# A change to a kernel

A Trainium2 kernel in raw Bass. Each change is traced through the code before it is run; then its result is given, and at the end why.

## The inputs

The reference program's inputs, by name, type and shape:

~~~text
x: float32 [12500, 64]
src: int32 [212500]
dst: int32 [212500]
edge_attr_64: float32 [212500, 64]
edge_weight1: float32 [212500, 1]
L0_gnn_conv1_Wl: float32 [64, 64]
L0_gnn_conv1_bl: float32 [64]
L0_gnn_conv1_Wr: float32 [64, 64]
L0_gnn_mlp_W1: float32 [64, 64]
L0_gnn_mlp_b1: float32 [64]
L0_gnn_mlp_W2: float32 [64, 64]
L0_gnn_mlp_b2: float32 [64]
L0_gnn_conv2_Wl: float32 [64, 64]
L0_gnn_conv2_bl: float32 [64]
L0_gnn_conv2_Wr: float32 [64, 64]
L1_gnn_u: float32 [16, 64]
L1_gnn_W1: float32 [128, 64]
L1_gnn_b1: float32 [64]
L1_gnn_g1: float32 [64]
L1_gnn_be1: float32 [64]
L1_gnn_W2: float32 [128, 64]
L1_gnn_b2: float32 [64]
L1_gnn_g2: float32 [64]
L1_gnn_be2: float32 [64]
L2_gnn_weight: float32 [64, 64]
L2_gnn_h_bias: float32 [64]
L3_gnn_W: float32 [64, 64]
L3_gnn_b: float32 [64]
~~~

## The kernel

This version passes the check below. Parts that the changes do not touch are left out, as marked.

~~~python
import concourse.bass as bass
from concourse import mybir
from contextlib import ExitStack
P = 128
N = 12500
E = 212500
H = 64
NT = -(-N // P)
NP = NT * P
C = 13
GROUPS = -(-E // (P * C))
ITERS = GROUPS // 2
# ... lines 13 to 15 left out
TB = 7
NB = NT // TB
BN = TB * P
HB = BN // 2
DITERS = NB // 2
# ... lines 21 to 34 left out
EARLY = NB - 1
BW = TB * P // 4
assert BEFORE % 2 == 0 and EARLY % 2 == 1 and BEFORE + EACH * (EARLY - 1) + EACH - 1 == GROUPS and NB == 2 * TB
# ... lines 38 to 41 left out
assert GROUPS == P and NB * TB == NT and NB % 2 == 0 and COARSE * FINE * SPAN == P * FC
# ... lines 43 to 45 left out
def gnn_program(nc, x_rows, x_feat, src_idx, dst_idx, src_flat, dst_flat, att, edge_feat, consts, valid, weights,
                cols, rows, out):
    f32, i32 = mybir.dt.float32, mybir.dt.int32
    f16, f8, u8, u16 = mybir.dt.float16, mybir.dt.float8e4, mybir.dt.uint8, mybir.dt.uint16
    ALU, ACT, AX = mybir.AluOpType, mybir.ActivationFunctionType, mybir.AxisListType
    V, S, T = nc.vector, nc.scalar, nc.tensor
    ctx = ExitStack()
    with ctx:
        def sb(name, shape, dt=f32):
            return ctx.enter_context(nc.sbuf_tensor(name, shape, dt))
        def sem(name):
            return ctx.enter_context(nc.semaphore(name))
        def sems(name, n=2):
            return [sem(f"{name}{i}") for i in range(n)]
# ... lines 60 to 78 left out
        area = sb("area", [P, 2 * BN + 2 * BN + 6 * TB * H + 2 * C * H])
        accum = area[:, 4 * BN + 6 * TB * H:].rearrange("p (s c f) -> p s c f", s=2, f=H)
        cst = sb("cst", [P, 2, P])
        ident, iota0 = cst[:, 0, :], cst[:, 1, :]
# ... lines 83 to 100 left out
        stats = sb("stats", [H, 2 * NB, 6])
        sta = area[:, 0:2 * BN].rearrange("p (s n) -> p s n", s=2)
        stb = area[:, 2 * BN:4 * BN].rearrange("p (s n) -> p s n", s=2)
        nod = area[:, 4 * BN:4 * BN + 6 * TB * H].rearrange("p (s a t f) -> p s a t f", s=2, a=3, f=H)
        ln = sb("ln", [P, 2, 3, TB])
        eft = sta
        ebuf = stb[:, :, 0:C * H].rearrange("p s (c f) -> p s c f", f=H)
        emsg = area[:, 4 * BN:4 * BN + 6 * TB * H].rearrange("p (s n) -> p s n", s=2)[:, :, 0:C * H]\
# ... lines 109 to 121 left out
        pair_oh = [area[:, u * PW:(u + 1) * PW].bitcast(f16).rearrange("p (g w k) -> p g w k", g=BT // BESIDE, k=BESIDE)
# ... lines 123 to 125 left out
        rest = area[:, 2 * PW:]
# ... lines 127 to 131 left out
        assert 2 * PW + 9 * P + 3 * P // 2 + P <= area.shape[1]
        lkv_t = sb("lkv_t", [P, 2, 3, P], f16)
        wxy = sb("wxy", [P, 4, H])
        thr = sb("thr", [P, BATCHES])
        found = sb("found", [P, 3, BATCHES])
        cell_i = sb("cell_i", [P, 2, BATCHES], i32)
        head_cmp = area[:, 0:BATCHES * COARSE].rearrange("p (b c) -> p b c", c=COARSE)
        dst_w = area[0:COARSE, BATCHES * COARSE:BATCHES * COARSE + FINE * SPAN].bitcast(i32)
        fine_f = area[0:COARSE, BATCHES * COARSE + FINE * SPAN:BATCHES * COARSE + FINE * SPAN + FINE].bitcast(i32)
        fine_s = area[:, 0:BATCHES * FINE].bitcast(i32).rearrange("p (b c) -> p b c", c=FINE)
        fine_cmp = area[:, BATCHES * FINE:2 * BATCHES * FINE].rearrange("p (b c) -> p b c", c=FINE)
        iota4 = sb("iota4", [P, PAIR, BESIDE], f16)
        caught = sb("caught", [P, BATCHES])
        deg_r = sb("deg_r", [P, NT])
        rmean = sb("rmean", [P, NT])
        by_mean = sb("by_mean", [P, 2, NT])
        top = sb("top", [P, 2])
# ... lines 149 to 154 stand in the diff
        parts = [t[:, 0:NT * H].bitcast(f16).rearrange("p (t a f) -> p t a f", a=2, f=H) for t in (wide, feat)]
        eps = sb("eps", [P, 1])
        msg_oh = [flat_of(oneh)[:, s * C * W // 4:(s + 1) * C * W // 4] for s in range(RING)]
        msg_hi, msg_lo = [[flat_of(gath)[:, (2 * a + h) * C * H // 2:(2 * a + h + 1) * C * H // 2].bitcast(f16)
                           .rearrange("p (c f) -> p c f", f=H) for h in range(2)] for a in range(2)]
        values_in = [t[:, h, 0:C * H].rearrange("p (c f) -> p c f", f=H) for t in (stb, sta) for h in range(2)]
        def onehots_of(t, kind=f8):
            return t.bitcast(kind).rearrange("p (c w) -> p c w", w=W)
# ... lines 163 to 168 stand in the diff
        need = sb("need", [1, EARLY, EACH])
        reach = sb("reach", [1, GROUPS - BEFORE])
        chk_n = sb("chk_n", [1, 2])
        banks = ctx.enter_context(nc.psum_tensor("banks", [P, 8, 512], f32))
        bank = [banks[:, i, :] for i in range(8)]
        window = [bank[7 * h][:, 0:W] for h in range(2)]
        iota_p = bank[3][:, 0:W]
        shift_p = bank[5][:, 0:H]
        iota_e = bank[6][:, 0:W]
        msg_p = [banks[:, 1 + 2 * h:3 + 2 * h, :].rearrange("p b n -> p (b n)")[:, 0:C * H]
                 .rearrange("p (c f) -> p c f", f=H) for h in range(2)]
        s_dst, s_par, s_att, s_xf, s_deg = sem("dst_in"), sem("params_in"), sem("att_in"), sem("xfeat_in"), sem("deg_moved")
        s_set = sem("constants_set")
        s_lim = sem("setup_steps")
        s_win = sem("windows_known")
        s_gate = sem("gate")
        s_pre = sem("pass_prepared")
        s_shift = sem("windows_shifted")
        s_pass = sem("pass_done")
        s_table = sem("table_stored")
        s_weighed = sem("onehots_placed")
        def hold(eng, s, value):
            eng.wait_ge(s, value)
            eng.sem_inc(s_gate, 1)
        class Pass:
            def __init__(self, name, gathers=True, sums=True):
# ... lines 195 to 198 left out
                self.onehot = sem(f"{name}_onehot")
                self.summed = sem(f"{name}_summed")
                self.added = sem(f"{name}_added")
# ... lines 202 to 206 left out
        s_emm = sem("edge_product")
        s_eh = sem("edge_act")
        s_esq = sem("edge_squared")
        s_eacc = sems("edge_accumulated")
        s_est = sems("edge_stored")
        s_hl, s_mul = sems("act_loaded", RING), sem("act_scaled")
        s_mad, s_msg = sem("act_shifted"), sem("message")
        s_oh, s_hi, s_lo = sems("message_onehots_moved", RING), sem("message_high"), sem("message_low")
        s_fold = sem("residual_steps")
        s_mean, s_zmean = sem("mean_steps"), sem("z_means")
        b_half, b_heads, b_res = sem("b_x_halves_in"), sem("b_lists_in"), sem("b_rows_in")
        b_find, b_fine, b_tab = sem("b_search_steps"), sem("b_fine_heads_in"), sem("b_fine_table")
        b_raw = sems("b_spans_in")
        b_pre, b_turn, b_ready = sem("b_fields"), sem("b_turned"), sem("b_fields_by_edge")
        b_oh, b_mm, b_ev = sem("b_onehot_steps"), sem("b_products"), sem("b_counts")
        b_st = sems("b_stored")
        b_sum, b_kept = sem("b_conv1_sums"), sem("b_conv1_kept")
        x_mm, x_ev, x_top, y_top = sem("x_products"), sem("x_kept"), sem("x_scale_steps"), sem("y_scale_steps")
        s_ok_in, s_ok = sem("counts_check_steps"), sem("counts_checked")
        h_in = [sems(f"h_slot{u}_half_in") for u in range(2)]
        h_mm, h_red, h_dve = sems("h_product", 3), sems("h_summed", 1), sems("h_steps", 1)
        s_mean_e = sem("edge_sums")
# ... lines 229 to 234 stand in the diff
            def __init__(self, name, steps, stores=True, of=None):
                self.steps = steps
                self.turn = sems(f"{name}_turn") if of is None else of.turn
                if stores:
                    self.stored = sems(f"{name}_stored") if of is None else of.stored
            def wait(self, eng, i, h, step):
                eng.wait_ge(self.turn[h], i * self.steps + step)
                if eng is nc.scalar or eng is nc.gpsimd:
                    eng.sem_inc(s_gate, 1)
        def done(ins, d, h):
            ins.then_inc(d.turn[h], 1)
        d_conv1, d_z, d_l1, d_l2 = (Turns("d_conv1", 7), Turns("d_z", 3, stores=False), Turns("d_l1", 15),
                                    Turns("d_l2", 13))
        d_mlp, d_dense = Turns("d_mlp", 11, stores=False), Turns("d_dense", 20)
        d_conv2 = Turns("d_conv2", 18, of=d_dense)
# ... lines 250 to 273 left out
        def gather(pool, p, n_win, windows, table, used, before, to=gath):
            first = before[0] * n_win + before[1]
            with pool.Fori(0, windows) as w:
                with pool.Fori(0, ITERS // 2) as j:
                    for v in range(2):
                        for h in range(2):
# ... lines 280 to 282 left out
                            for c in range(C):
                                pool.indirect_dma_start(
                                    out=to[:, h, c, 0:H], out_offset=None, in_=table[:, :],
                                    in_offset=bass.IndirectOffsetOnAxis(ap=idx[:, slot, c:c + 1], axis=0),
                                ).then_inc(p.rows_in[h], 16)
        def sum_groups(pe, p, n_win, rows_of, rows_are_in, width=H):
            pe.sem_inc(p.summed, RING)
# ... lines 290 to 304 left out
        def add_windows(dve, p, n_win, before, width=H, weigh=False, scale=None):
# ... lines 306 to 309 left out
            dve.sem_inc(p.added, 2)
# ... lines 311 to 358 left out
            dve.sem_inc(s_pass, 1)
        def blk(t, lo, hi, b, half=None):
            if half is None:
                return t[lo:hi, bass.ds(b * BN, BN)]
            return t[lo:hi, bass.ds(b * BN + half * HB, HB)]
# ... lines 364 to 373 left out
        def nodes(h, j):
            return nb(h, j)[:, 0:TB * H].rearrange("p (t f) -> p t f", t=TB)
        def halves(t, h, lo, hi):
            return [t[lo:hi, h, j * HB:(j + 1) * HB] for j in range(2)]
        def turns(eng, d, steps, place=lambda step: step, period=None):
# ... lines 379 to 383 left out
            def run(i, parts):
                for _, h, back, step, work in sorted(parts, key=lambda part: part[:2]):
                    d.wait(eng, i - back, h, step)
                    ins = work(2 * (i - back) + h, h)
                    if ins is None:
                        eng.sem_inc(d.turn[h], 1)
# ... lines 390 to 395 left out
        def open_turns(pe, d):
            for h in range(2):
                pe.sem_inc(d.turn[h], 1)
        def store(sp, d, table):
            for h in range(2):
                sp.sem_inc(d.stored[h], 16)
            with sp.Fori(0, DITERS) as i:
                for h in range(2):
                    hold(sp, d.turn[h], (i + 1) * d.steps + 1)
                    sp.dma_start(table[bass.ds((2 * i + h) * BN, BN), :].rearrange("(t p) f -> p t f", p=P),
# ... lines 406 to 408 left out
            sp.sem_inc(s_table, 1)
        def stored(eng, d, i_block, h):
            hold(eng, d.stored[h], 16 * ((i_block - h) // 2) + 16)
        def feat_by_node(b, h):
            for t in range(TB):
                last = T.matmul(nb(h, 0)[:, t * H:(t + 1) * H], sta[0:H, h, t * P:(t + 1) * P], ident[0:H, 0:H],
                                start=True, stop=True)
            return last
        def node_by_feat(src):
            def work(b, h):
                for t in range(TB):
                    j, at = divmod(t, 4)
                    last = T.matmul(nb(h, 1 + j)[H:P, at * P:(at + 1) * P], nod[:, h, src, t, :], ident,
# ... lines 422 to 424 left out
        def take_feat(b, h):
            S.copy(sta[H:P, h, 0:4 * P], nb(h, 1)[H:P, 0:4 * P])
            return S.copy(sta[H:P, h, 4 * P:BN], nb(h, 2)[H:P, 0:3 * P])
        def times_w(w):
            def work(b, h):
                for t in range(TB):
                    last = T.matmul(nb(h, 3)[:, t * H:(t + 1) * H], sta[H:P, h, t * P:(t + 1) * P], wts[H:P, w, :],
# ... lines 432 to 434 left out
        def sums_to_sta(b, h):
            return S.copy(sta[0:H, h, :], blk(feat, 0, H, b))
# ... lines 437 to 441 left out
        def ln_square(b, h):
            return S.activation(nod[:, h, 2, :, :], nod[:, h, 1, :, :], ACT.Square)
        def ln_var(b, h):
            return V.tensor_reduce(ln[:, h, 1, :], nod[:, h, 2, :, :], AX.X, ALU.add)
        def ln_std(b, h):
            return S.activation(ln[:, h, 1, :], ln[:, h, 1, :], ACT.Sqrt, bias=eps[:, :], scale=1.0 / H)
        def ln_rstd(b, h):
            return V.reciprocal(ln[:, h, 1, :], ln[:, h, 1, :])
        def ln_scale(to):
            def work(b, h):
                return V.tensor_tensor(nod[:, h, to, :, :], nod[:, h, 1, :, :], over_features(ln[:, h, 1, :]),
                                       ALU.mult)
            return work
        def keep_resid(b, h):
            return S.copy(tiles(resid, b), nod[:, h, 1, :, :])
# ... lines 457 to 460 left out
        def add_resid(b, h, j=0):
            return V.tensor_tensor(nod[:, h, 1, :, :], nodes(h, j), tiles(resid, b), ALU.add)
# ... lines 463 to 476 left out
        def two_banks(h, j):
            return banks[:, 4 * h + j:4 * h + j + 2, :].rearrange("p b n -> p (b n)")[:, 0:BN]
        def hi_lo(h, j):
            return two_banks(h, j).rearrange("p (t a f) -> p t a f", a=2, f=H)
# ... lines 481 to 490 left out
        def scale_pe(pe, w, s):
            pe.wait_ge(s, 1)
            T.matmul(bank[7][0:1, 0:P], top[:, w:w + 1], ident, start=True, stop=True).then_inc(s, 1)
            pe.wait_ge(s, 5)
            T.matmul(bank[7][:, P:P + 2], ones[0:1, :], scale[0:1, w, :], start=True, stop=True).then_inc(s, 1)
        def high_act(act, w, to, src, s):
            act.wait_ge(s, 7)
            S.activation(to, src, ACT.Identity, scale=scale[:, w, 0:1]).then_inc(s, 1)
        def low_dve(dve, w, to, src, high, s):
            dve.wait_ge(s, 8)
            V.scalar_tensor_tensor(to, src, scale[:, w, 0:1], high, ALU.mult, ALU.subtract).then_inc(s, 1)
# ... lines 502 to 507 left out
        def search_pool(pool):
# ... lines 509 to 515 left out
            for b in range(BATCHES):
                wait(pool, b_pre, 11 * (b - 1))
                for q, flat in enumerate((src_flat, dst_flat)):
# ... lines 519 to 522 left out
        def coarse_dve(dve):
# ... lines 524 to 528 left out
            V.tensor_scalar(iota_w[0:COARSE, 0, 0:COARSE], ident[0:COARSE, 0:COARSE], found[0:COARSE, 0, 0:1], None,
# ... lines 530 to 600 left out
        def build_pe(pe):
            def turn(b):
                pe.wait_ge(b_pre, 11 * (b + 1))
                wait(pe, b_ready, b)
                for q in range(3):
                    last = T.matmul(bank[6][:, q * P:(q + 1) * P], lkv[:, q, :], ident_h[:, 0, :], start=True, stop=True)
# ... lines 607 to 619 left out
            def sums(j, k, g):
# ... lines 621 to 625 left out
                for s in range((g - 1) * NT // (GRP - 1), g * NT // (GRP - 1)):
                    last = T.matmul(bank[4 + u][:, 0:2 * H + 1], slab[u].bitcast(f8)[:, s * P:(s + 1) * P],
# ... lines 628 to 639 left out
        def build_act(act):
            def ready(b, u):
                act.wait_ge(b_turn, b + 1)
                S.copy(lkv_t[:, u, :, :].rearrange("p q e -> p (q e)"), bank[6][:, 0:3 * P]).then_inc(b_ready, 1)
            ready(0, 0)
            def slot(j, k, i):
                if there(j):
# ... lines 647 to 649 left out
                    for g in range(GRP):
                        act.wait_ge(b_mm, GRP * j + g + 1)
                        to = slab[u].bitcast(u16).rearrange("p (s n) -> p s n", s=NT)[:, :, 8 * g:8 * (g + 1)]
                        S.copy(to.rearrange("p s (b d) -> p b s d", d=2),
# ... lines 654 to 681 left out
        def product(pe, k, i, u, to, of, end):
            for half in range(2):
                hold(pe, h_in[u][half], 16 * (k * TITERS + i + 1))
                for t in range(half * NT // 2, (half + 1) * NT // 2):
                    last = T.matmul(to, tile_in[u].bitcast(f8)[:, t * P:(t + 1) * P],
# ... lines 687 to 690 left out
        def times_counts(pe, k, src):
            with pe.Fori(0, TITERS) as i:
                for u in range(2):
                    hold(pe, h_red[k - 1], 2 * i + u + 1)
                    to = bank[u][:, 0:2 * H]
                    T.matmul(to, ident_h[:, 1, :], parts[src][:, bass.ds(2 * i + u, 1), :, :]
                             .rearrange("p t a f -> p (t a f)"), start=True, stop=False)
                    product(pe, k, i, u, to, parts[src], False)
            if k < 2:
                pe.wait_ge(h_mm[k], 4 * TITERS + 4)
                pe.sem_inc(h_mm[k + 1], 4)
        def hop_dve(dve, k, to):
            dve.sem_inc(h_red[k - 1], 2)
            per = 4
            with dve.Fori(0, TITERS) as i:
                for u in range(2):
# ... lines 707 to 712 left out
                    dve.sem_inc(h_red[k - 1], 1)
# ... lines 714 to 716 left out
                    def part(a):
                        return parts[to][:, at, a, :].rearrange("p t f -> p (t f)")
                    V.tensor_copy(part(0), nod[:, u, 1, 0, :]).then_inc(h_dve[k - 1], 1)
                    hold(dve, h_dve[k - 1], b + 3)
                    V.tensor_tensor(part(1), nod[:, u, 1, 0, :], part(0), ALU.subtract).then_inc(h_dve[k - 1], 1)
        def parts_of(k, a):
            return parts[k][:, :, a, :]
        L2_STEPS = 20
        PARTS_AT = {2: (0, 1), 3: (2, 3), 4: (4, 5), 5: (6, 7), 6: (8, 9, 10), 7: (11, 12, 13)}
        def l2_steps(eng, b, steps):
            for step, work in steps:
                hold(eng, l_turn, L2_STEPS * b + step)
                work(b, 1).then_inc(l_turn, 1)
        def part_load(act, b, j):
            n = NB * b + j
# ... lines 732 to 737 stand in the diff
            return lambda b, h: V.tensor_tensor(block_rows[:, k % 2, :, 1, :], nod[:, h, 0, :, :],
                                                block_rows[:, k % 2, :, 0, :], ALU.subtract)
        def keep_block(k):
            return lambda b, h: S.copy(parts[0][:, bass.ds(b * TB, TB), :, :], block_rows[:, k % 2, :, :, :])
        def some_by_feat(lo, hi):
            def work(b, h):
                for t in range(lo, hi):
                    last = T.matmul(nb(h, 0)[H:P, (t - lo) * P:(t - lo + 1) * P], nod[:, h, 1, t, :], ident,
                                    start=True, stop=True)
                return last
            return work
        def take_some(lo, hi):
            return lambda b, h: S.copy(sta[H:P, h, lo * P:hi * P], nb(h, 0)[H:P, 0:(hi - lo) * P])
        def times_last_w(b, h):
            for t in range(TB):
                last = T.matmul(nb(h, 0)[:, t * H:(t + 1) * H], sta[H:P, h, t * P:(t + 1) * P], wts[H:P, W_L3, :],
                                start=True, stop=True)
            return last
        def early_act(act, b, k, groups):
            part_load(act, b, 0)
            part_load(act, b, 1)
# ... lines 759 to 785 stand in the diff
            pe.wait_ge(p_att.rows_in[h], 16 * C * (k + 1))
            for c in range(C):
                last = T.matmul(window[h][0:H, :], near[:, h, c, :], oneh[:, h, c, :], start=(c == 0), stop=(c == C - 1))
            last.then_inc(p_att.summed, 1)
# ... lines 790 to 795 stand in the diff
            pe.wait_ge(s_w3, 3)
            def step(b, k, st):
                if st == 0:
# ... lines 799 to 806 stand in the diff
            with pe.Fori(0, EARLY // 2) as i:
                for s in range(2 * EACH):
                    att_group(pe, BEFORE + 2 * EACH * i + s, BEFORE // 2 + EACH * i + s // 2, s % 2)
                    step(2 * i + s // EACH, s // EACH, s % EACH)
            for s in range(EACH - 1):
                q = BEFORE + EACH * (EARLY - 1) + s
                att_group(pe, q, q // 2, q % 2)
                step(EARLY - 1, EARLY - 1, s)
            pe.wait_ge(p_att.summed, GROUPS + RING)
            pe.sem_inc(h_mm[1], 1)
            for st in range(2):
                step(EARLY, EARLY, st)
            for j in range(NB):
                part_product(pe, EARLY, EARLY, j, last_block=True)
# ... lines 821 to 826 stand in the diff
            V.memset(feat[0:H, :], 0.0).then_inc(s_pre, 1)
# ... lines 828 to 834 stand in the diff
                V.tensor_copy(group_w[:, h, 1, :], att_s[:, at, :].rearrange("p a c -> p (a c)")).then_inc(s_weighed, 1)
                hold(dve, s_weighed, q + 1)
                hold(dve, p_att.summed, q + 3)
                for c in range(C):
                    ins = V.tensor_scalar(oneh[:, h, c, :], iota_p, group_w[:, h, 0, c:c + 1],
                                          group_w[:, h, 1, c:c + 1], ALU.is_equal, ALU.mult)
                ins.then_inc(p_att.onehot, 1)
            def add(q, h):
                at = base_i[0:1, q:q + 1] if isinstance(q, int) else base_i[0:1, bass.ds(q, 1)]
                first = dve.value_load(at, min_val=0, max_val=NP)
                hold(dve, p_att.summed, q + RING + 1)
                hold(dve, p_att.added, q + 2)
                V.tensor_tensor(feat[0:H, bass.ds(first, W)], feat[0:H, bass.ds(first, W)], window[h][0:H, :], ALU.add)\
                    .then_inc(p_att.added, 1)
            def hop_sums(j):
                t = sums_a[:, j * TB * H:(j + 1) * TB * H] if j < FEW \
# ... lines 851 to 862 stand in the diff
                if st == 1:
                    l2_steps(dve, b, [(17, scaled_rows), (18, high_of_block(k)), (19, low_of_block(k))])
                for j in PARTS_AT.get(st, ()):
                    part_added(b, j)
            for q in range(2):
                place(q, q)
            dve.wait_ge(s_w3, 2)
            V.tensor_scalar(w3[:, 2:3], bank[4][:, 0:1], 1e-30, float(ROOT_H) / TOP, ALU.max, ALU.mult).then_inc(s_w3, 1)
            dve.wait_ge(s_w3, 3)
            V.reciprocal(w3[:, 0:1], w3[:, 2:3]).then_inc(s_w3, 1)
            V.tensor_scalar(w3[:, 1:2], w3[:, 2:3], 1.0 / COUNT_UNIT, None, ALU.mult).then_inc(s_w3, 1)
            dve.wait_ge(s_w3, 5)
            V.memset(sums_a, 0.0).then_inc(s_pre, 1)
            V.memset(sums_b, 0.0).then_inc(s_pre, 1)
            dve.wait_ge(s_pre, 9)
# ... lines 878 to 881 left out
            with dve.Fori(0, EARLY // 2) as i:
                for s in range(2 * EACH):
                    q = BEFORE + 2 * EACH * i + s
                    add(q, s % 2)
                    place(q + 2, s % 2)
                    step(2 * i + s // EACH, s // EACH, s % EACH)
            for s in range(EACH - 1):
                q = BEFORE + EACH * (EARLY - 1) + s
                add(q, q % 2)
                if q + 2 < GROUPS:
                    place(q + 2, q % 2)
                step(EARLY - 1, EARLY - 1, s)
            for st in range(2):
                step(EARLY, EARLY, st)
            def to_parts(j):
                dve.wait_ge(f_hi, j + 1)
                V.tensor_tensor(tiles(parts_of(1, 1), j), nod[:, j % 2, 0, :, :], tiles(parts_of(1, 0), j), ALU.subtract)\
# ... lines 899 to 905 stand in the diff
                                       ALU.mult).then_inc(f_sc, 1)
                if j > 0:
                    to_parts(j - 1)
            to_parts(NB - 1)
        H_STEPS = [8 * TITERS]
        def counts_hold(eng):
            eng.wait_ge(s_ok, 1)
            return eng.value_load(ok_i[0:1, 0:1], min_val=0, max_val=1)
        def back_to_rows(sp):
            sp.dma_start(rdeg, degree_row.to_broadcast([H, NP])).then_inc(s_deg, 16)
        def edges_to_sums_sp(sp, n_win, early=False):
            load_lists(sp, 1, s_eh, edge=True)
            for h in range(2):
                sp.wait_ge(s_est[h], 16 * ITERS + 16)
                if early:
# ... lines 921 to 941 left out
        def _(sp):
# ... lines 943 to 945 left out
            for to, half, w in ((0, 0, W_CONV1), (1, 1, W_CONV1), (2, 0, W_CONV2), (3, 1, W_CONV2)):
                for lo in (0, H):
                    sp.dma_start(wxy[lo:lo + H, to, :], weights[half * H:(half + 1) * H, w, :]).then_inc(s_par, 16)
# ... lines 949 to 960 left out
            with sp.If(ok > 0):
                for u in range(2):
                    sp.wait_ge(b_st[u], 16 * TITERS)
                for h in range(2):
                    sp.sem_inc(d_dense.stored[h], 16)
                def store_last(i, h):
                    hold(sp, d_dense.turn[h], i * d_dense.steps + 1)
                    sp.dma_start(tab_l1[bass.ds((2 * i - 2 + h) * BN, BN), :].rearrange("(t p) f -> p t f", p=P),
# ... lines 969 to 974 left out
                sp.sem_inc(s_table, 1)
# ... lines 976 to 979 left out
                for h in range(2):
                    sp.sem_inc(d_out.stored[h], 16)
                def store_out(i, h):
                    hold(sp, d_out.turn[h], i * d_out.steps + 1)
                    sp.dma_start(out[bass.ds((2 * i - 2 + h) * BN, BN), :].rearrange("(t p) f -> p t f", p=P),
# ... lines 985 to 1009 left out
        def edges_to_sums_pool(pool, n_win, tables, before, early=False):
# ... lines 1011 to 1018 left out
            pool.sem_inc(s_mul, RING if early else 2)
# ... lines 1020 to 1029 left out
            if early:
                gather(pool, p_att, n_win, 1, tab_l2, p_att.summed, (before, 1), to=near)
# ... lines 1032 to 1034 left out
        def _(pool):
# ... lines 1036 to 1043 left out
            pool.iota(need[:, :, :], pattern=[[BN, EARLY], [0, EACH]], base=BN, channel_multiplier=0,
# ... lines 1045 to 1061 left out
        def _(act):
# ... lines 1063 to 1065 left out
            for g in range(NB):
                act.wait_ge(x_mm, g + 1)
                both = banks[:, 2 * (g % 4):2 * (g % 4) + 2, :].rearrange("p b n -> p (b n)")[:, 0:BN]\
                    .rearrange("p (t a f) -> p t a f", a=2, f=H)
                S.copy(x_lin[:, g * TB:(g + 1) * TB, :], both[:, :, 0, :])
                S.copy(x_root[:, g * TB:(g + 1) * TB, :], both[:, :, 1, :]).then_inc(x_ev, 1)
# ... lines 1072 to 1074 left out
            S.activation(dinv[:, :], dinv2[:, :], ACT.Sqrt).then_inc(s_dg, 1)
            def in_halves(t):
                return t.rearrange("p (j n) -> p j n", j=2)
            def mlp_in(b, h):
                return S.activation(sta[0:H, h, :], two_banks(h, 0)[0:H, :], ACT.Relu, bias=col[0:H, C_BL1:C_BL1 + 1])
            def mlp_mid(b, h):
                return S.activation(in_halves(stb[0:H, h, :]), banks[0:H, 4 * h + 2:4 * h + 4, 0:HB], ACT.Relu,
                                    bias=col[0:H, C_B1:C_B1 + 1])
            def mlp_out(b, h):
                return S.activation(in_halves(sta[0:H, h, :]), banks[0:H, 4 * h:4 * h + 2, 0:HB], ACT.Identity,
                                    bias=col[0:H, C_B2:C_B2 + 1])
            def keep_lin(b, h):
                return S.copy(tiles(y_lin, b), hi_lo(h, 2)[:, :, 0, :])
# ... lines 1088 to 1091 left out
            def relu(to, j0, c):
                def work(b, h):
                    for j in range(2):
                        last = S.activation(halves(to, h, 0, H)[j], nb(h, j0 + j)[0:H, 0:HB], ACT.Relu,
# ... lines 1096 to 1098 left out
            def h_to_root(b, h):
                for j in range(2):
                    last = S.activation(blk(feat, H, P, b, j), nb(h, j)[H:P, 0:HB], ACT.Identity,
                                        bias=col[H:P, C_B2:C_B2 + 1])
                return last
            def root_to_sta(b, h):
                return S.copy(sta[H:P, h, :], blk(feat, H, P, b))
            def sta_to_root(b, h):
                return S.copy(blk(feat, H, P, b), sta[H:P, h, :])
            def z_to_feat(b, h):
                for j in range(2):
                    last = S.activation(blk(feat, 0, H, b, j), nb(h, j)[0:H, 0:HB], ACT.Identity,
                                        bias=col[0:H, C_BZ:C_BZ + 1])
                return last
            def z_silu(b, h):
                return S.activation(sta[0:H, h, :], blk(feat, 0, H, b), ACT.Silu, scale=bnz[:, 2:3], bias=bnz[:, 3:4])
            def keep_hop(b, h):
                return S.copy(tiles(hop, b), nod[:, h, 0, :, :])
            def edges_to_sums_act(n_win, early=False):
                for h in range(2):
                    act.sem_inc(s_est[h], 16)
                    act.sem_inc(s_oh[h], 16)
                with act.Fori(0, ITERS) as i:
                    for h in range(2):
                        hold(act, s_eh, 2 * i + h + RING + 1)
                        hold(act, s_eacc[1], 2 * i + h + 1)
                        S.activation(emsg[:, h, :, :], ebuf[:, h, :, :], ACT.Square).then_inc(s_esq, 1)
# ... lines 1126 to 1131 left out
                S.activation(bn[:, 2, :], bn[:, 1, :], ACT.Sqrt, bias=eps[:, :]).then_inc(s_bn, 1)
                act.sem_inc(s_msg, 2)
                if early:
                    act.sem_inc(s_lo, 2)
                    act.wait_ge(s_bn, 16)
                    with act.Fori(0, ITERS // 8) as i:
                        for v in range(16):
# ... lines 1139 to 1141 left out
                            S.activation(msg_p[h], emsg[:, h, :, :], ACT.Silu).then_inc(s_msg, 1)
                            hold(act, s_msg, q + 3)
                            hold(act, p_msg.summed, q + 3)
                            S.activation(msg_hi[h], msg_p[h], ACT.Identity, scale=scale[:, 0, 0:1]).then_inc(s_hi, 1)
                else:
                    with act.Fori(0, n_win) as w:
                        with act.Fori(0, ITERS // 8) as i:
                            for v in range(16):
# ... lines 1150 to 1153 left out
                                S.activation(gath[:, h, :, 0:H], emsg[:, h, :, :], ACT.Silu).then_inc(s_msg, 1)
                turns(act, d_z, [(2, z_to_feat)])
                act.wait_ge(s_bnz, 2)
                S.activation(bnz[:, 2:3], bnz[:, 1:2], ACT.Sqrt, bias=eps[0:H, :]).then_inc(s_bnz, 1)
# ... lines 1158 to 1161 left out
            with act.If(ok > 0):
                turns(act, d_dense, [*ln_act(7), (14, keep_resid), (16, take_feat), (17, sta_to_root)],
                      DENSE_AT.get, DENSE_PERIOD)
                edges_to_sums_act(n_win, early=True)
                with act.Fori(0, EARLY // 2) as i:
                    for k in range(2):
                        early_act(act, 2 * i + k, k, BEFORE + EACH * (2 * i + k))
                early_act(act, EARLY - 1, EARLY - 1, BEFORE + EACH * (EARLY - 1))
                early_act(act, EARLY, EARLY, GROUPS)
                turns(act, d_out, ln_act(7), LAST_AT.get, DENSE_PERIOD)
            with act.Else():
                turns(act, d_conv1, [(2, relu(sta, 0, C_BL1)), (4, relu(stb, 2, C_B1)), (6, h_to_root)])
                act.wait_ge(s_dg, 12)
                S.activation(dinv[:, :], dinv2[:, :], ACT.Sqrt).then_inc(s_dg, 1)
# ... lines 1176 to 1187 left out
        def _(pe):
# ... lines 1189 to 1193 left out
            T.matmul(bank[0][:, 0:P], diag[:, :], ident, start=True, stop=True)
            T.matmul(bank[1][:, 0:P], base_f[:, :], ident, start=True, stop=True).then_inc(s_lim, 1)
# ... lines 1196 to 1198 left out
            T.matmul(bank[3][0:1, 0:P], lim[:, 2:3], ident, start=True, stop=True).then_inc(s_lim, 1)
# ... lines 1200 to 1203 left out
            for g in range(NB):
                half, at = divmod(g, NB // 2)
                lo, hi = half * H, (half + 1) * H
                wait(pe, x_ev, g - 3)
                for t in range(TB):
                    last = T.matmul(bank[2 * (g % 4) + t // 4][:, (t % 4) * P:(t % 4 + 1) * P],
                                    x_half[lo:hi, (at * TB + t) * P:(at * TB + t + 1) * P],
                                    wxy[lo:hi, 0:2, :].rearrange("p a f -> p (a f)"), start=True, stop=True)
# ... lines 1212 to 1215 left out
            T.matmul(bank[7][0:NT, 0:P], rmean[:, :], ident, start=True, stop=True).then_inc(s_dg, 2)
            pe.wait_ge(s_ok_in, 3)
            T.matmul(bank[6][:, 0:3], ones[:, :], chk[:, 0:3], start=True, stop=True)
            T.matmul(bank[6][0:1, P:2 * P], chk[:, 1:2], ident, start=True, stop=True).then_inc(s_ok_in, 1)
            def mlp_by_feat(b, h):
                for t in range(TB):
                    last = T.matmul(nb(h, t // 4)[0:H, (t % 4) * P:(t % 4 + 1) * P], nod[:, h, 0, t, :], ident,
                                    start=True, stop=True)
                return last
            def mlp_layer(w, to, src):
                def work(b, h):
                    pe.sem_inc(s_gate, 1)
                    for j in range(2):
                        last = T.matmul(nb(h, to + j)[0:H, 0:HB], wts[0:H, w, :], halves(src, h, 0, H)[j],
# ... lines 1230 to 1232 left out
            def mlp_by_node(b, h):
                for t in range(TB):
                    last = T.matmul(nb(h, 2 + t // 4)[:, (t % 4) * P:(t % 4 + 1) * P], sta[0:H, h, t * P:(t + 1) * P],
# ... lines 1236 to 1238 left out
            turns(pe, d_mlp, [(3, mlp_by_feat), (5, mlp_layer(W_MLP1, 2, sta)), (7, mlp_layer(W_MLP2, 0, stb)),
# ... lines 1240 to 1247 left out
            def mlp1(b, h):
                pe.sem_inc(s_gate, 1)
                for j in range(2):
                    last = T.matmul(nb(h, 2 + j)[0:H, 0:HB], wts[0:H, W_MLP1, :], halves(sta, h, 0, H)[j],
# ... lines 1252 to 1261 left out
            def conv2(b, h):
                for t in range(TB):
                    last = T.matmul(nb(h, 0)[:, t * H:(t + 1) * H], sta[:, h, t * P:(t + 1) * P], wts[:, W_CONV2, :],
                                    start=True, stop=True)
                return last
            def dense(k, of, first, last):
                def work(b, h):
                    for t in range(first, last):
                        half, u = divmod(TB * h + t, 2)
                        to = nb(h, t // 4)[:, (t % 4) * P:(t % 4 + 1) * P]
                        if k > 0:
                            T.matmul(to, ident_h[:, 1, :],
                                     of[:, bass.ds(TB * b + t, 1), :, :].rearrange("p t a f -> p (t a f)"),
                                     start=True, stop=False)
                        product(pe, k, TB * ((b - h) // 2) + half, u, to, of, k == 0)
# ... lines 1277 to 1282 left out
            def edges_to_sums_pe(early=False):
                def add_up(n, src, first, last):
                    for lo, hi in ((0, CA), (CA, C)):
                        ins = T.matmul(bank[n][:, 0:(hi - lo) * H], ones[:, :],
                                       src[:, lo:hi, :].rearrange("p c f -> p (c f)"),
                                       start=first and lo == 0, stop=last and hi == C)
                    return ins
                pe.wait_ge(s_eacc[0], 1)
                pe.sem_inc(s_eacc[1], 2)
# ... lines 1292 to 1311 left out
                if early:
                    pe.sem_inc(p_msg.summed, RING)
# ... lines 1314 to 1336 left out
            with pe.If(ok > 0):
                pe.wait_ge(y_top, 10)
                pe.sem_inc(h_mm[0], 4)
                open_turns(pe, d_dense)
                turns(pe, d_dense, [(1, dense(0, rows2, 0, 3)), (2, dense(0, rows2, 3, 5)),
                                    (3, dense(0, rows2, 5, TB)), (14, node_by_feat(1)),
                                    (17, times_w(W_L1X))], DENSE_AT.get, DENSE_PERIOD)
# ... lines 1344 to 1347 left out
                turns(pe, d_out, [(1, dense(2, parts[0], 0, 3)), (2, dense(2, parts[0], 3, 5)),
                                  (3, dense(2, parts[0], 5, TB))],
                      LAST_AT.get, DENSE_PERIOD)
            with pe.Else():
# ... lines 1352 to 1357 left out
                T.matmul(bank[2][:, 0:NT], diag[0:NT, :], ident[0:NT, 0:NT], start=True, stop=True).then_inc(s_dg, 1)
# ... lines 1359 to 1370 left out
        def _(dve):
# ... lines 1372 to 1380 left out
            V.tensor_reduce(lim[:, 1:2], bank[1][:, 0:P], AX.X, ALU.max).then_inc(s_lim, 1)
            dve.wait_ge(s_lim, 6)
            V.tensor_tensor(lim[:, 2:3], lim[:, 1:2], lim[:, 0:1], ALU.subtract).then_inc(s_lim, 1)
            V.tensor_scalar(diag[:, :], ident, lim[:, 0:1], None, ALU.mult).then_inc(s_lim, 1)
            dve.wait_ge(s_lim, 9)
            V.tensor_copy(base_f[:, :], bank[2][:, 0:P]).then_inc(s_lim, 1)
            V.tensor_copy(base_i[:, :], bank[2][0:1, 0:P]).then_inc(s_lim, 1)
            V.tensor_reduce(lim[0:1, 3:4], bank[3][0:1, 0:P], AX.X, ALU.max).then_inc(s_lim, 1)
            dve.wait_ge(s_lim, 12)
            V.tensor_copy(span_i[:, :], lim[0:1, 3:4]).then_inc(s_lim, 1)
            V.tensor_tensor(dst_f[:, :, :], dst_f[:, :, :],
                            base_f[:, :].rearrange("p (g o) -> p g o", o=1).to_broadcast([P, GROUPS, C]),
                            ALU.subtract).then_inc(s_lim, 1)
            dve.wait_ge(s_lim, 14)
            dve.sem_inc(s_win, 1)
# ... lines 1396 to 1401 stand in the diff
                    .then_inc(s_fold, 1)
            fine_dve(dve)
            dve.wait_ge(b_res, 16)
            fold_bias(R_BL2)
            dve.wait_ge(x_ev, NB)
            scale_dve(dve, 0, x_lin, x_top)
            low_dve(dve, 0, rows1[:, :, H:2 * H], x_lin, rows1[:, :, 0:H], x_top)
            build_dve(dve)
            dve.wait_ge(b_kept, NT)
            dve.wait_ge(b_pre, 11 * BATCHES)
            V.tensor_scalar(deg_n[:, :], deg_r[:, :], 1.0 / COUNT_UNIT, 1.0, ALU.mult, ALU.add).then_inc(s_dg, 1)
            V.tensor_scalar(rmean[:, :], deg_r[:, :], 1.0 / COUNT_UNIT, 1.0, ALU.mult, ALU.max).then_inc(s_dg, 1)
            V.tensor_reduce(chk[:, 0:1], caught[:, :], AX.X, ALU.add).then_inc(s_ok_in, 1)
            V.tensor_reduce(chk[:, 1:2], caught[:, :], AX.X, ALU.max).then_inc(s_ok_in, 1)
            V.tensor_reduce(chk[:, 2:3], deg_r[:, :], AX.X, ALU.add).then_inc(s_ok_in, 1)
# ... lines 1417 to 1445 left out
            dve.sem_inc(s_ok, 1)
# ... lines 1447 to 1450 left out
            def keep_root(b, h):
                return V.tensor_scalar(tiles(y_root, b), hi_lo(h, 2)[:, :, 1, :], 1.0, None, ALU.mult)
# ... lines 1453 to 1476 left out
            def plus_row(d, j, r):
                def work(b, h):
                    stored(dve, d, b, h)
                    return V.tensor_tensor(nod[:, h, 0, :, :], nodes(h, j), row_b(r), ALU.add)
                return work
            def mean_to_sta(b, h):
                return V.tensor_tensor(sta[0:H, h, :], blk(feat, 0, H, b), blk(rdeg, 0, H, b), ALU.mult)
# ... lines 1484 to 1489 left out
            def both_parts(k):
                def work(b, h):
                    hold(dve, h_mm[k], 2 * TB * (b + 1) + 4)
                    return V.tensor_reduce(nod[:, h, 1, :, :], hi_lo(h, 0).rearrange("p t a f -> p t f a"), AX.X, ALU.add)
# ... lines 1494 to 1498 left out
            def edges_to_sums_dve(n_win, before, early=False):
                V.memset(accum[:, 0, :, :], 0.0).then_inc(s_eacc[0], 1)
                dve.sem_inc(s_eh, RING)
# ... lines 1502 to 1511 left out
                with dve.Fori(0, ITERS) as i:
                    for h in range(2):
# ... lines 1514 to 1518 left out
                        for half, (lo, hi) in enumerate(((0, CA), (CA, C))):
                            last = V.tensor_tensor(
                                ebuf[:, h, lo:hi, :], gath[:, h, lo:hi, 0:H],
                                bank[2 * h + half][:, 0:(hi - lo) * H].rearrange("p (c f) -> p c f", f=H), ALU.add)
# ... lines 1523 to 1559 left out
                def message_sums():
                    V.tensor_reduce(top[:, 0:1], bn[:, 3, :], AX.X, ALU.max, apply_absolute_value=True).then_inc(s_bn, 1)
                    dve.sem_inc(p_msg.added, 2)
# ... lines 1563 to 1621 left out
                V.bn_stats(stats[:, 2 * NB - 1, :], feat[0:H, NP - HB:N]).then_inc(s_bnz, 1)
# ... lines 1623 to 1641 left out
            def plus_self(b, h):
                return V.tensor_tensor(nod[:, h, 1, :, :], nodes(h, 0), tiles(hop, b), ALU.add)
# ... lines 1644 to 1653 left out
            def scaled(b, h):
                return V.scalar_tensor_tensor(nod[:, h, 0, :, :], nodes(h, 0), w3[:, 0:1], by_tile(dinv, b), ALU.mult,
# ... lines 1656 to 1664 left out
            with dve.If(ok > 0):
                turns(dve, d_dense, [(4, both_parts(0)), (5, to_mean), (6, plus_resid), *ln_dve(7), (13, ln_scale(1)),
                                     (19, plus_row(d_dense, 3, R_B1)), (20, clear_padding)],
                      DENSE_AT.get, DENSE_PERIOD)
                dve.wait_ge(s_deg, 32)
                edges_to_sums_dve(n_win, 0, early=True)
                dve.wait_ge(l_turn, L2_STEPS * NB + 1)
# ... lines 1672 to 1674 left out
                turns(dve, d_out, [(4, both_parts(2)), (5, last_scaled), (6, plus_resid),
                                   *ln_dve(7), (13, result_d)], LAST_AT.get, DENSE_PERIOD)
# ... lines 1677 to 1761 left out
~~~

## The check

Each version is built for the chip and then run in the instruction-level simulator with its race detector on. The run must end, and the outputs must be finite and agree with the reference within bounds. A version can fail by a data race, a semaphore race, a deadlock, NaN or inf, wrong values, a read of memory that it has not written, or a refusal by the build. The simulator fills memory that was never written with NaN and refuses most reads of bytes that still belong to an earlier tile.

## Change 1, to the kernel above

~~~diff
--- before.py
+++ after.py
@@ -149,6 +149,7 @@
         scale = sb("scale", [P, 2, 2])
         chk = sb("chk", [P, 4])
         w3 = sb("w3", [P, 3])
+        pair_id = sb("pair_id", [P, H])
         ok_i = sb("ok_i", [1, 1], i32)
         ident_h = sb("ident_h", [P, 2, P], f16)
         tile_in = [flat_of(t)[:, 0:TW] for t in (gath, oneh)]
@@ -163,6 +164,7 @@
         near = flat_of(gath)[:, 0:2 * C * H].rearrange("p (s c f) -> p s c f", s=2, f=H)
         part_in = [flat_of(gath)[:, 2 * C * H:2 * C * H + TB * BW].rearrange("p (t n) -> p t n", t=TB),
                    area[:, 4 * BN + 6 * TB * H:4 * BN + 6 * TB * H + TB * BW].rearrange("p (t n) -> p t n", t=TB)]
+        part_sums = [area[:, 4 * BN + TB * H:4 * BN + 3 * TB * H], sta[:, 1, :]]
         block_rows = sta[:, 0, :].bitcast(f16).rearrange("p (u t a f) -> p u t a f", u=2, t=TB, a=2)
         FEW = 10
         sums_a, sums_b = wide[:, NT * H:NT * H + FEW * TB * H], area[:, 2 * BN:2 * BN + (NB - FEW) * TB * H]
@@ -229,6 +231,7 @@
         l_turn = sem("l2_turn")
         c_in, c_mm, c_ev = p_hop[0].rows_in, sem("part_product"), sem("part_half_added")
         f_sc, f_hi, f_lo = sem("first_hop_scaled"), sem("first_hop_high"), sem("first_hop_low")
+        c_cp, c_nd = sem("part_copied"), sem("part_by_node")
         s_w3 = sem("last_weights_bound")
         s_bn, s_bnz, s_dg = sem("bn_steps"), sem("bnz_steps"), sem("degree_steps")
         class Turns:
@@ -732,6 +735,10 @@
             hold(act, c_mm, n + 1)
             act.dma_start(part_in[j % 2], counts[j * TB:(j + 1) * TB, :, bass.ds(b * BW, BW)]
                           .rearrange("t p n -> p t n")).then_inc(c_in[j % 2], 16)
+        def part_copy(n, u):
+            hold(nc.scalar, c_mm, n + 3)
+            hold(nc.scalar, c_nd, n + 1)
+            S.copy(part_sums[u], two_banks(u, 1)).then_inc(c_cp, 1)
         def high_of_block(k):
             return lambda b, h: V.tensor_copy(block_rows[:, k % 2, :, 0, :], nod[:, h, 0, :, :])
         def low_of_block(k):
@@ -759,27 +766,48 @@
             hold(act, p_att.added, groups + 2)
             l2_steps(act, b, [(1, sums_to_sta), *ln_act(4), (11, keep_resid), (13, take_some(0, 4)), (15, take_some(4, TB)),
                               (20, keep_block(k))])
+            if k == EARLY:
+                part_copy(NB * b, 0)
             for j in range(NB):
+                if k < EARLY:
+                    part_copy(NB * b + j, j % 2)
                 if j + 2 < NB:
                     part_load(act, b, j + 2)
+                if k == EARLY and j + 1 < NB:
+                    part_copy(NB * b + j + 1, (j + 1) % 2)
                 if k == EARLY:
                     act.wait_ge(f_sc, j + 1)
                     S.copy(tiles(parts_of(1, 0), j), nod[:, j % 2, 0, :, :]).then_inc(f_hi, 1)
         def part_product(pe, b, k, j, last_block=False):
             n, u = NB * b + j, j % 2
             hold(pe, c_in[u], 16 * (NB // 2 * b + j // 2 + 1))
-            hold(pe, c_ev, 2 * n + 1)
+            hold(pe, c_cp, n + 1)
             hold(pe, l_turn, L2_STEPS * b + (21 if last_block else 20))
+            by_tile_in = part_in[u].bitcast(f8)
+            for m, (lo, hi) in enumerate(((0, 4), (4, TB))):
+                to = bank[4 * u + 1 + m][:, 0:(hi - lo) * P].rearrange("p (t n) -> p t n", n=P)
+                for s in range(TB):
+                    last = T.matmul(to, block_rows[:, k % 2, s, :, :].rearrange("p a f -> p (a f)"),
+                                    by_tile_in[:, lo:hi, s * P:(s + 1) * P], start=(s == 0), stop=(s == TB - 1))
+            last.then_inc(c_mm, 1)
+        def part_nodes(pe, b, j, last_block=False):
+            n, u = NB * b + j, j % 2
+            hold(pe, c_cp, n + 3)
+            hold(pe, c_ev, n + 1)
             for t in range(TB):
-                to = two_banks(u, 1)[:, t * P:(t + 1) * P]
+                to = bank[4][:, t * H:(t + 1) * H]
+                last = T.matmul(to, part_sums[u][:, t * P:(t + 1) * P], pair_id[:, :], start=True, stop=not last_block)
                 if last_block:
-                    T.matmul(to, ident_h[:, 1, :], parts[0][:, j * TB + t, :, :].rearrange("p a f -> p (a f)"),
-                             start=True, stop=False)
-                for s in range(TB):
-                    last = T.matmul(to, part_in[u].bitcast(f8)[:, t, s * P:(s + 1) * P],
-                                    block_rows[:, k % 2, s, :, :].rearrange("p a f -> p (a f)"),
-                                    start=(s == 0 and not last_block), stop=(s == TB - 1))
-            last.then_inc(c_mm, 1)
+                    for a in range(2):
+                        last = T.matmul(to, ident_h[:, 1, :], parts[0][:, j * TB + t, a, :], start=False, stop=(a == 1))
+            last.then_inc(c_nd, 1)
+        def part_group(pe, b, k, js):
+            for m, j in enumerate(js):
+                part_product(pe, b, k, j)
+                if m > 0:
+                    part_nodes(pe, b, js[m - 1])
+            if js:
+                part_nodes(pe, b, js[-1])
         def att_group(pe, q, k, h):
             hold(pe, p_att.added, q + 1)
             hold(pe, p_att.onehot, q + 1)
@@ -790,6 +818,8 @@
         def early_pe(pe):
             pe.sem_inc(p_att.summed, RING)
             pe.sem_inc(c_mm, 2)
+            pe.sem_inc(c_cp, 2)
+            pe.sem_inc(c_nd, 2)
             pe.sem_inc(l_turn, 1)
             pe.wait_ge(s_w3, 1)
             T.matmul(bank[4][:, 0:1], ones[H:P, :], w3[H:P, 2:3], start=True, stop=True).then_inc(s_w3, 1)
@@ -799,8 +829,7 @@
                     l2_steps(pe, b, [(2, feat_by_node)])
                 if st == 1:
                     l2_steps(pe, b, [(11, some_by_feat(0, 4)), (14, some_by_feat(4, TB)), (16, times_last_w)])
-                for j in PARTS_AT.get(st, ()):
-                    part_product(pe, b, k, j)
+                part_group(pe, b, k, PARTS_AT.get(st, ()))
             with pe.Fori(0, BEFORE // 2) as i:
                 for h in range(2):
                     att_group(pe, 2 * i + h, i, h)
@@ -821,6 +850,9 @@
                 if j == NB - 2:
                     pe.wait_ge(c_mm, NB * EARLY + j + 3)
                     pe.sem_inc(h_mm[1], 3)
+                if j > 0:
+                    part_nodes(pe, EARLY, j - 1, last_block=True)
+            part_nodes(pe, EARLY, NB - 1, last_block=True)
             pe.wait_ge(f_lo, NB)
         def early_dve(dve, l2_work, scaled_rows):
             V.tensor_reduce(w3[H:P, 2:3], wts[H:P, W_L3, :], AX.X, ALU.max, apply_absolute_value=True).then_inc(s_w3, 1)
@@ -828,7 +860,7 @@
             V.tensor_copy(iota_p, iota0).then_inc(s_pre, 1)
             dve.wait_ge(s_pre, 7)
             dve.sem_inc(p_att.added, 2)
-            dve.sem_inc(c_ev, 3)
+            dve.sem_inc(c_ev, 1)
             def place(q, h):
                 at = bass.ds(q, 1)
                 V.tensor_copy(group_w[:, h, 0, :], dst_f[:, at, :].rearrange("p a c -> p (a c)"))
@@ -851,12 +883,10 @@
                     else sums_b[:, (j - FEW) * TB * H:(j - FEW + 1) * TB * H]
                 return t.rearrange("p (t f) -> p t f", f=H)
             def part_added(b, j):
-                n, u = NB * b + j, j % 2
-                hold(dve, c_mm, n + 3)
-                hold(dve, c_ev, 2 * n + 3)
-                V.tensor_tensor(hop_sums(j), hop_sums(j), hi_lo(u, 1)[:, :, 0, :], ALU.add).then_inc(c_ev, 1)
-                hold(dve, c_ev, 2 * n + 4)
-                V.tensor_tensor(hop_sums(j), hop_sums(j), hi_lo(u, 1)[:, :, 1, :], ALU.add).then_inc(c_ev, 1)
+                n = NB * b + j
+                hold(dve, c_nd, n + 3)
+                hold(dve, c_ev, n + 1)
+                V.tensor_tensor(hop_sums(j), hop_sums(j), nodes(1, 0), ALU.add).then_inc(c_ev, 1)
             def step(b, k, st):
                 if st == 0:
                     l2_steps(dve, b, l2_work)
@@ -899,7 +929,7 @@
                     .then_inc(f_lo, 1)
             for j in range(NB):
                 part_added(EARLY, j)
-                dve.wait_ge(c_ev, 2 * (NB * EARLY + j) + 5)
+                dve.wait_ge(c_ev, NB * EARLY + j + 2)
                 if j >= 2:
                     dve.wait_ge(f_lo, j - 1)
                 V.scalar_tensor_tensor(nod[:, j % 2, 0, :, :], hop_sums(j), 1.0 / COUNT_UNIT, by_tile(dinv2, j), ALU.mult,
@@ -1396,6 +1426,7 @@
             n_win = n_windows(dve)
             dve.wait_ge(s_par, 192)
             V.tensor_copy(ident_h[:, 0, :], ident)
+            V.tensor_tensor(pair_id[:, :], ident[:, 0:H], ident[:, H:P], ALU.add)
             V.tensor_scalar(ident_h[:, 1, :], ident, COUNT_UNIT, None, ALU.mult)
             def fold_bias(r):
                 V.tensor_tensor(resid[:, :, :], resid[:, :, :], row[:, r:r + 1, :].to_broadcast([P, NT, H]), ALU.add)\
~~~

### Trace

1. The hunks, in order.
   - `pair_id`: new SBUF tensor [128,64] f32.
   - `part_sums`: slot 0 is `area[:, 4*BN+TB*H : 4*BN+3*TB*H]`, slot 1 is `sta[:, 1, :]`.
   - New semaphores `c_cp`, `c_nd`.
   - `part_copy` on ScalarE: banks 4u+1 and 4u+2 into `part_sums[u]`.
   - `early_act`: copies placed among the loads.
   - `part_product`: operands swapped, waits on `c_cp`.
   - `part_nodes`: `part_sums[u]` times `pair_id` into `bank[4]`.
   - `part_group`: pipelines the two. `early_pe` seeds `c_cp` and `c_nd` with 2, and its last loop runs nodes one part late.
   - `early_dve`: `c_ev` seed 3 to 1; `part_added` is one add from `nodes(1, 0)`; the `c_ev` wait is renumbered.
   - `pair_id` is filled on VectorE.

2. Constants. `-(-212500 // 1664)` gives GROUPS = 128, NT = 98, NB = 14, EARLY = 13, BN = 896. The assert gives BEFORE + 9·0 aside, BEFORE + 12·EACH + EACH − 1 = 128, so BEFORE + 13·EACH = 129. `PARTS_AT` has a key 7, and the tail runs `range(EACH - 1)`. For all parts to be taken there, EACH must be at least 9. An even nonnegative BEFORE then gives EACH = 9, BEFORE = 12. The ordinary blocks run stages 0 to 8 and block 12 runs stages 0 to 7.

3. Shapes. Product: stationary is 128 rows by (a f) = 128 columns, moving is 4·128 = 512 or 3·128 = 384 columns. Each output fits one bank, and the 896 columns are contiguous across two banks. `part_sums[0]` has 2·448 = 896 columns and `sta[:, 1, :]` has 896. Nodes: `part_sums.T @ pair_id` adds rows f and f+64, giving [128,64] at `bank[4]`, 7·64 = 448 columns. The value agrees with the old sum over `a`. In the last block the two `ident_h` matmuls follow the `start=True` matmul of the same t, before the next t clears any bits, so the accumulation is sound.

4. `pair_id` writer: `V.tensor_tensor(pair_id[:, :], ident[:, 0:H], ident[:, H:P], ALU.add)` after `s_par` 192, both inputs at partition 0. It is read much later, after VectorE steps that `early_pe` waits for through `s_w3`. Growth is 256 bytes per partition.

5. Counts. `c_cp` starts at 2; product n waits n+1, so copies through n−2 are done and its banks are free. Copy n waits `c_mm` n+3 (product n done) and `c_nd` n+1 (nodes n−2 done), so its SBUF slot is free of the earlier part. Nodes n waits `c_cp` n+3 (copy n) and `c_ev` n+1 (add n−1, with seed 1). Add n waits `c_nd` n+3 (nodes n) and `c_ev` n+1. First trip n = 0: product waits 1 against 2, copy waits 3 and 1, nodes waits 3 and 1. All can be met.

6. Does the final block deadlock? ScalarE issues loads 0 and 1, copy 0, load 2, copy 1, then waits `f_sc` 1. PE runs product 0, product 1, nodes 0; VectorE adds part 0 and raises `f_sc`. Load 2 needs product 0 only, and copy 1 needs product 1 only. The last trip j = 13 has no further load or copy. No cycle appears.

7. Does `sta[:, 1, :]` collide with the layer steps? `l2_steps` calls `work(b, 1)`, so `sums_to_sta` writes `sta[0:H, 1, :]`, and `take_some` writes `sta[H:P, 1, ...]`. Within a block, products wait `l_turn` 20b+20, past `times_last_w`. That side is closed, and it also frees `bank[4]`, whose layer reader is step 17.

8. From one ordinary block to the next, say 0 to 1. Before `sums_to_sta(1)` ScalarE holds `p_att.added` at groups+2, with groups = 12+9 = 21, so 23. That value comes from `add(20)`, stage 8 of block 0. VectorE had already run stage 7 with `part_added` 11, 12, 13, the last holding `c_nd` 16, which means nodes 13 are finished. The reads of `sta[:, 1, :]` therefore precede the write, and the `bank[4]` reads precede that add on VectorE. This closes through the ninth stage.

9. From block 12 to block 13. `early_act(act, EARLY, EARLY, GROUPS)` holds `p_att.added` at 130. This comes from `add(127)`, and 127 = 12+108+7, so it is stage 7. In the tail loop `add(q, q % 2)` precedes `step(EARLY - 1, EARLY - 1, s)`, so 130 arrives before `part_added(12, 11)`, 12 and 13. Stage 8, which closed step 8, does not exist here.

10. Is another wait enough? ScalarE's last copy of block 12 is n = 181. It waits `c_mm` 184 and `c_nd` 182, which cover nodes through 179. Then `part_load` of block 13 waits `c_mm` 183 and 184, products only. The first layer step waits `l_turn` 261, which ScalarE's own `keep_block` of block 12 produced long before. None refers to nodes 181.

11. PE at that point: product 11, product 12, nodes 11, product 13, nodes 12, nodes 13. Nodes 181 hold `c_cp` 184, which copy 181 raises, and read `part_sums[1]` = `sta[:, 1, :]`. Copy 181 releases PE to read, and ScalarE goes on to `S.copy(sta[0:H, h, :], blk(feat, 0, H, b))` with h = 1. Partitions 0 to 63 of the same 896 columns are read by PE and written by ScalarE with no wait between. The Trainium skill's overview states that engines run independently and order only through semaphores.

12. `bank[4]` at the same seam: `feat_by_node(13)` on PE waits `l_turn` 262, raised by `sums_to_sta`. VectorE may still be in `part_added(12, 13)` reading `nodes(1, 0)`, which is `bank[4]`. PE does not wait on `c_ev` before that write. The Trainium skill's PSUM page requires semaphores by bank and quadrant for such a pair, so this is a second unordered pair.

13. Weighing. The arithmetic, shapes, counts and the ordinary block hand-over hold. The hand-over from block 12 to 13 leaves the new reads of `sta[:, 1, :]` and `bank[4]` unordered with the layer's first writes. The missing edge on `sta` does not depend on the schedule, and it comes before any wrong value could reach the output. The forecast is a data race.

Verdict before the run: it fails with a data race (chance of passing: 6 in 100).

### Result

The version failed with a data race.

~~~text
RaceCondition: Single-core race (core 0)
WRITE(area) without proper synchronization with prior op WRITE(area) which is Activation instruction #2189, but this WRITE is only synchronized with Activation instructions through #2186.
Prior Instruction I-6583 : ACT TensorCopy out=[dt.float32@area_set+896:[[7936, 128], [1, 896]]] in=[dt.float32@banks_set+2560:[[4096, 128], [1, 896]]]  update:S[part_copied]++1
Current Instruction I-6594 : ACT TensorCopy out=[dt.float32@area_set+896:[[7936, 64], [1, 896]]] in=[dt.float32@feat_set+11648:[[12672, 64], [1, 896]]]  update:S[l2_turn]++1
~~~

## Trying a fix

Steps 9 to 12 found this hand-over. I-6583 is `part_copy` 181 into `sta[:, 1, :]`; I-6594 is `sums_to_sta(13)`, since 11648 = 13·896. No wait covers #2189, only #2186. ScalarE needs `c_ev` at `NB * b + 1`, which also covers nodes 181 and `bank[4]`.

~~~diff
--- before.py
+++ after.py
@@ -765,4 +765,5 @@
             part_load(act, b, 1)
             hold(act, p_att.added, groups + 2)
+            hold(act, c_ev, NB * b + 1)
             l2_steps(act, b, [(1, sums_to_sta), *ln_act(4), (11, keep_resid), (13, take_some(0, 4)), (15, take_some(4, TB)),
                               (20, keep_block(k))])
~~~

With seed 1, add 181 raises `c_ev` to 183, the value block 13 awaits. It follows nodes 181 and copy 181, and `l_turn` carries the order on to `feat_by_node`. Block 0 awaits the seed; later ordinary blocks already had this order. No awaited add needs the coming layer, so no cycle appears. The remaining risk is a hidden fault in the last block or its left-out successors. Chance of passing: 84 in 100.

The patched version passed the check.

The run confirms that `hold(act, c_ev, NB * b + 1)` cures the reported race; the patched version was not run on a chip. That `bank[4]` needed the cover rests on the code, since no run reported or tested it alone. The change stays whole. What is given up is the overlap of `sums_to_sta(13)` with add 181; its overlap with nodes 181 was itself a fault.

## Why change 1 failed

The deciding rule is the message's: on ScalarE, even a same-engine write must be synchronized with the prior write to the same bytes. Before the change, the part sums never touched `sta[:, 1, :]` or `bank[4]`, and `l_turn` ordered the layer steps there.

On a chip the named pair alone may be harmless, since the skill calls ScalarE strict FIFO. The same missing wait lets ScalarE overwrite the buffer before nodes 181 read it on PE. The overview calls such unsynced access a real hazard (not run).

The trace in hindsight. The forecast was right. Steps 9 to 11 decided it: 127 = 12 + 108 + 7, and no wait reaches nodes 181. Step 11 named PE's read against the ScalarE write; the message reports copy 181 against that write, a pair the step passed over, with the same missing wait.

Step 6, "copy 1 needs product 1 only", is false: copy 183 also holds `c_nd` 184, meaning nodes through 181.

Step 7, "whose layer reader is step 17", is incomplete: `add_resid` also reads `bank[4]` at step 3, and `take_some` at steps 13 and 15. All of these come before `l_turn` 20b+20, so the conclusion of the step stands.

Step 12, "PE does not wait on `c_ev` before that write", is false: nodes 181 hold `c_ev` 182, which covers add 180. Add 181 stays uncovered, so the second fault stands, though the message does not name it. The patched version does not have it: ScalarE waits for `c_ev` 183, past add 181, before the `l_turn` step that releases `feat_by_node(13)`.

To carry over. When a change puts a new staging buffer into memory that a per-block layer step rewrites, check the hand-over from the shorter block into the last one, and ask for a wait that covers both the last staging write, even on the same engine, and its last reader.
